# A change to a kernel

A Trainium2 kernel in raw Bass. Each change is traced through the code before it is run; then its result is given, and at the end why.

## The reference

~~~python
import numpy as np
import jax
import jax.numpy as jnp
def _softmax(x, axis=-1):
    return jax.nn.softmax(x, axis=axis)
def _gelu(x):
    return jax.nn.gelu(x, approximate=True)
def _silu(x):
    return jax.nn.silu(x)
def _sigmoid(x):
    return jax.nn.sigmoid(x)
def _layernorm(x, axis=-1, eps=1e-05):
    m = jnp.mean(x, axis=axis, keepdims=True)
    v = jnp.var(x, axis=axis, keepdims=True)
    return (x - m) / jnp.sqrt(v + eps)
def _scatter_add(tgt, idx, src, axis=0):
    return tgt.at[idx].add(src)
def _segment_sum(src, seg, n):
    return jax.ops.segment_sum(src, seg, n)
kernel_name = 'mk_macaron_d1_jaxref_r4_4d23a0'
def setup_inputs(seed: int=0):
    np.random.seed(seed)
    _w = jnp.asarray
    def _L0_attn_setup():
        import jax, jax.numpy as jnp
        import numpy as np
        EPS = 1e-08
        key = jax.random.key(seed)
        k0, k1, k2, k3 = jax.random.split(key, 4)
        B, S, D = (8, 512, 256)
        scale = 1.0 / np.sqrt(D)
        x = jax.random.normal(k0, (B, S, D), dtype=jnp.float32)
        Wq = jax.random.normal(k1, (D, D), dtype=jnp.float32) * scale
        Wk = jax.random.normal(k2, (D, D), dtype=jnp.float32) * scale
        Wv = jax.random.normal(k3, (D, D), dtype=jnp.float32) * scale
        return {'x': x, 'Wq': Wq, 'Wk': Wk, 'Wv': Wv}
    _L0_attn_in = _L0_attn_setup()
    def _L0_ffn_setup():
        import jax, jax.numpy as jnp
        import numpy as np
        D_MODEL = 256
        H_SHARED = 512
        H_ROUTED = 256
        N_EXPERTS = 8
        TOP_K = 2
        key = jax.random.key(seed)
        ks = jax.random.split(key, 8)
        B, T = (2, 512)
        sc_d = 1.0 / np.sqrt(D_MODEL)
        sc_hs = 1.0 / np.sqrt(H_SHARED)
        sc_hr = 1.0 / np.sqrt(H_ROUTED)
        return {'x': jax.random.normal(ks[0], (B, T, D_MODEL), dtype=jnp.float32), 'router_w': jax.random.normal(ks[1], (N_EXPERTS, D_MODEL), dtype=jnp.float32) * sc_d, 'router_bias': jnp.zeros((N_EXPERTS,), dtype=jnp.float32), 'sw1': jax.random.normal(ks[2], (D_MODEL, H_SHARED), dtype=jnp.float32) * sc_d, 'sw3': jax.random.normal(ks[3], (D_MODEL, H_SHARED), dtype=jnp.float32) * sc_d, 'sw2': jax.random.normal(ks[4], (H_SHARED, D_MODEL), dtype=jnp.float32) * sc_hs, 'ew1': jax.random.normal(ks[5], (N_EXPERTS, D_MODEL, H_ROUTED), dtype=jnp.float32) * sc_d, 'ew2': jax.random.normal(ks[6], (N_EXPERTS, H_ROUTED, D_MODEL), dtype=jnp.float32) * sc_hr}
    _L0_ffn_in = _L0_ffn_setup()
    _d = {'L0_attn_x': _L0_attn_in['x'], 'L0_attn_Wq': _L0_attn_in['Wq'], 'L0_attn_Wk': _L0_attn_in['Wk'], 'L0_attn_Wv': _L0_attn_in['Wv'], 'L0_ffn_router_w': _L0_ffn_in['router_w'], 'L0_ffn_router_bias': _L0_ffn_in['router_bias'], 'L0_ffn_sw1': _L0_ffn_in['sw1'], 'L0_ffn_sw3': _L0_ffn_in['sw3'], 'L0_ffn_sw2': _L0_ffn_in['sw2'], 'L0_ffn_ew1': _L0_ffn_in['ew1'], 'L0_ffn_ew2': _L0_ffn_in['ew2']}
    _x0 = _d['L0_attn_x']
    _d['L0_attn_x'] = jax.random.normal(jax.random.fold_in(jax.random.key(seed), 1), (8, 1024, 256), dtype=_x0.dtype)
    del _x0
    return _d
def reference(L0_attn_x, L0_attn_Wq, L0_attn_Wk, L0_attn_Wv, L0_ffn_router_w, L0_ffn_router_bias, L0_ffn_sw1, L0_ffn_sw3, L0_ffn_sw2, L0_ffn_ew1, L0_ffn_ew2):
    def _L0_attn_ref(x, Wq, Wk, Wv):
        import jax, jax.numpy as jnp
        import numpy as np
        EPS = 1e-08
        D = x.shape[-1]
        q = jnp.einsum('bsd,ed->bse', x, Wq)
        k = jnp.einsum('bsd,ed->bse', x, Wk)
        v = jnp.einsum('bsd,ed->bse', x, Wv)
        fk = jnp.fft.rfft(k, axis=-1)
        fk = fk / (jnp.abs(fk) + EPS)
        fq = jnp.fft.rfft(q, axis=-1)
        fq = fq / (jnp.abs(fq) + EPS)
        fv = jnp.fft.rfft(v, axis=-1)
        fkv = jnp.cumsum(fk * fv, axis=-2)
        values_hat = jnp.fft.irfft(fkv * jnp.conj(fq), n=D, axis=-1)
        return x + values_hat
    def _L0_ffn_ref(x, router_w, router_bias, sw1, sw3, sw2, ew1, ew2):
        import jax, jax.numpy as jnp
        import numpy as np
        D_MODEL = 256
        H_SHARED = 512
        H_ROUTED = 256
        N_EXPERTS = 8
        TOP_K = 2
        B, T, C = x.shape
        xf = x.reshape(-1, C)
        shared_out = jax.nn.silu(xf @ sw1) * (xf @ sw3) @ sw2
        s = jax.nn.sigmoid((xf @ router_w.T).astype(jnp.float32))
        sel_scores = s + router_bias.astype(jnp.float32)
        _, topk_idx = jax.lax.top_k(sel_scores, TOP_K)
        s_sel = jnp.take_along_axis(s, topk_idx, axis=1)
        denom = s_sel.sum(axis=1, keepdims=True)
        gates = jnp.where(denom > 1e-09, s_sel / (denom + 1e-09), 1.0 / TOP_K).astype(x.dtype)
        one_hot = jax.nn.one_hot(topk_idx, N_EXPERTS, dtype=x.dtype)
        comb = jnp.einsum('nke,nk->ne', one_hot, gates)
        h = jax.nn.gelu(jnp.einsum('nd,edh->neh', xf, ew1), approximate=False)
        y = jnp.einsum('neh,ehd->ned', h, ew2)
        routed_out = jnp.einsum('ned,ne->nd', y, comb)
        return (shared_out + routed_out).reshape(B, T, C)
    x = L0_attn_x
    x = x + 0.5 * _L0_ffn_ref(_layernorm(x, axis=-1), L0_ffn_router_w, L0_ffn_router_bias, L0_ffn_sw1, L0_ffn_sw3, L0_ffn_sw2, L0_ffn_ew1, L0_ffn_ew2)
    x = x + _L0_attn_ref(_layernorm(x, axis=-1), L0_attn_Wq, L0_attn_Wk, L0_attn_Wv)
    x = x + 0.5 * _L0_ffn_ref(_layernorm(x, axis=-1), L0_ffn_router_w, L0_ffn_router_bias, L0_ffn_sw1, L0_ffn_sw3, L0_ffn_sw2, L0_ffn_ew1, L0_ffn_ew2)
    return x
_drawn_inputs = setup_inputs
def setup_inputs(seed=0):
    import zlib
    import numpy as np
    out = dict(_drawn_inputs(seed))
    spreads = {'L0_ffn_router_bias': (0.0, 0.1)}
    factors = {}
    for name, (base, spread) in spreads.items():
        noise = np.random.default_rng([zlib.crc32(name.encode()), seed]).standard_normal(out[name].shape)
        drawn = base * np.exp(spread * noise) if base else spread * noise
        out[name] = jnp.asarray(drawn.astype(out[name].dtype))
    for name, factor in factors.items():
        out[name] = (out[name] * factor).astype(out[name].dtype)
    return out
~~~

## The kernel

This version passes the check below. Parts that the changes do not touch are left out, as marked.

~~~python
from contextlib import ExitStack
import numpy as np
import concourse.bass as bass
from concourse import mybir
F32 = mybir.dt.float32
F32R = mybir.dt.float32r
BF16 = mybir.dt.bfloat16
I32 = mybir.dt.int32
ALU = mybir.AluOpType
ACT = mybir.ActivationFunctionType
AX = mybir.AxisListType
P = 128
B, S, D = 8, 1024, 256
TOKENS = B * S
TILES = TOKENS // P
J = 4
CH = TILES // J
N = J * P
KD = D // P
FS = 512
M = FS // P
E, TOPK = 8, 2
HR = 256
CAP = TOKENS + P
ROW = D + 8
LISTS = TOPK * E
RB = TILES + E - 2
BLOCKS = TOPK * RB
PAIRS = BLOCKS // 2
HALF = PAIRS // 2
SPARE = E * P
RS = E * CAP + SPARE
TRASH = LISTS * P + TOPK * SPARE
TURNS = [(PAIRS - i + 3) // 4 for i in range(4)]
LN_EPS, FFT_EPS, GATE_EPS = 1e-5, 1e-8, 1e-9
NF = D // 2
NW = D + 2
DVE_A, DVE_T = 76, 43
C_ID, C_TRI, C_ONE, C_RESE, C_RESJ = 0, 128, 256, 384, 416
C_BASE, C_ONE8, C_THR, C_BLK, C_END = 480, 496, 504, 568, 568 + BLOCKS
def constants():
# ... lines 42 to 60 left out
    w[0] = 1.0 / D
    inv = np.concatenate([w * np.cos(ang.T), -w * np.sin(ang.T)]).astype(np.float32)
    tok = (p[:, None] + P * np.arange(TILES)[None, :]).astype(np.float32)
    fill = np.zeros((TRASH, ROW), np.float32)
    fill[:, D] = TOKENS + np.arange(TRASH)
    sign = ((1.0 - 2.0 * (np.arange(D) % 2)) / D).astype(np.float32).reshape(1, D)
    return {"c_main": c, "c_sign": sign, "c_fwd": fwd, "c_inv": inv, "c_tok": tok, "c_fill": fill}
class Tally:
    def __init__(self, eng, sem):
        self.eng, self.sem, self.n, self.reg = eng, sem, 0, 0
    def link(self, ins):
        self.n += 1
        ins.then_inc(self.sem, 1)
    def settle(self):
        self.eng.wait_ge(self.sem, self.reg + self.n)
def run_steps(eng, step, lo, a, b, hi, unroll, tally=None, per_turn=0):
    for s in range(lo, a):
        step(s, s % unroll, s // unroll)
    n0 = tally.n if tally else 0
    if b == a:
        for s in range(b, hi):
            step(s, s % unroll, s // unroll)
        return
    with eng.Fori(0, (b - a) // unroll) as i:
        if tally:
            tally.reg = i * per_turn
        for u in range(unroll):
            step(i * unroll + (a + u), (a + u) % unroll, i + a // unroll)
    if tally:
        assert tally.n - n0 == per_turn, (tally.n - n0, per_turn)
        tally.reg = 0
        tally.n = n0 + per_turn * ((b - a) // unroll)
    for s in range(b, hi):
        step(s, s % unroll, s // unroll)
def inside(c, n):
    return not isinstance(c, int) or 0 <= c < n
def atleast(eng, sem, value):
    if not isinstance(value, int) or value > 0:
        eng.wait_ge(sem, value)
def build(nc, x, wq, wk, wv, rw, rb, sw1, sw3, sw2, ew1, ew2, c_main, c_fwd, c_inv, c_tok, c_fill, c_sign, out):
    ctx = ExitStack()
    with ctx:
        def sb(name, shape, dt):
            return ctx.enter_context(nc.sbuf_tensor(name, shape, dt))
        def sem(name):
            return ctx.enter_context(nc.semaphore(name))
        lists = nc.dram_tensor("lists", (TOPK * RS, ROW), F32, kind="Internal").ap()
        sums = [nc.dram_tensor(f"sums{i}", (TOKENS + TRASH, D), F32, kind="Internal").ap() for i in range(2)]
        X = sb("X", [P, TILES, D], F32)
        EW = {(w, h): sb(f"ew{w}_{h}", [P, E * KD * HR], F32R) for w in (1, 2) for h in "hl"}
        cst = sb("cst", [P, C_END], F32)
        tok = sb("tok", [P, TILES], F32)
# ... lines 113 to 115 left out
        table = sb("table", [1, 2 * BLOCKS + LISTS], I32)
# ... lines 117 to 123 left out
        ident = cst[:, C_ID:C_ID + P]
# ... lines 125 to 130 left out
        def place(phase, name, shape, dt, at=None):
            size = int(np.prod(shape[1:])) * (2 if dt == BF16 else 4)
            if at is None:
                at = cursor.get(phase, 0)
                cursor[phase] = (at + size + 31) // 32 * 32
            where[name] = at
            assert at + size <= region_size, (phase, name, at + size, region_size)
            return nc.alloc_sbuf_tensor_at(f"{phase}_{name}", shape, dt, offset=region_at + at)
        where = {}
        SW = {(w, h): place("a", f"sw{w}{h}", [P, 2 * FS], F32R) for w in (1, 3, 2) for h in "hl"}
        RW = {h: place("a", f"rw{h}", [P, KD, E], F32R) for h in "hl"}
        rows = place("a", "rows", [P, 2, J, ROW], F32)
        XT = {h: place("a", f"xt{h}", [P, 2, KD, N], F32R) for h in "hl"}
        U = {h: place("a", f"u{h}", [P, M, N], F32R) for h in "hl"}
        gate_u = place("a", "gate_u", [P, 2, N], F32)
        prob = place("a", "prob", [P, J, E], F32)
        small = place("a", "small", [P, 15, J, E], F32)
        slots = place("a", "slots", [P, 2, 2, J], I32)
        inc_b = place("a", "inc_b", [P, 2, LISTS, J], BF16)
        raw_sw = {1: place("w", "raw_sw1", [P, 2 * FS], F32, where["rows"]),
# ... lines 151 to 156 left out
        XB = place("b", "xb", [P, 4, 2, ROW], F32)
        XBT = {h: place("b", f"xbt{h}", [P, 2, KD, 2, P], F32R) for h in "hl"}
        HB = place("b", "hb", [P, 2, 2, HR], F32)
        HT = {h: place("b", f"ht{h}", [P, 2, KD, 2, P], F32R) for h in "hl"}
        YB = place("b", "yb", [P, 4, 2, D], F32)
        goal = place("b", "goal", [P, 4, 2], I32)
        over = place("b", "over", [1, LISTS, TILES], F32)
        past = place("b", "past", [1, 2, BLOCKS, E], F32)
        line = place("b", "line", [1, 6, BLOCKS], F32)
        WF = {h: place("t", f"wf{h}", [P, KD, 3, NW], F32R) for h in "hl"}
        WI = {h: place("t", f"wi{h}", [P, 2, D], F32R) for h in "hl"}
        sign = place("t", "sign", [1, D], F32R)
        XN = place("t", "xn", [P, J, D], F32)
        XA = {h: place("t", f"xa{h}", [P, KD, N], F32R) for h in "hl"}
        FK = place("t", "fk", [P, 2, N], F32)
        PR = place("t", "pr", [P, 2, N], F32)
        FQ = place("t", "fq", [P, 2, N], F32)
        RN = place("t", "rn", [P, 2, N], F32)
        CUM = place("t", "cum", [P, 2, N], F32)
        ny = place("t", "ny", [P, 96], F32)
        PN = {h: place("t", f"pn{h}", [1, J, P], F32R) for h in "hl"}
        PQ = place("t", "pq", [P, 2, N], F32)
        PS = place("t", "ps", [P, 2, N], F32, where["rn"])
        KV = place("t", "kv", [P, 2, N], F32, where["fq"])
        VH = {h: place("t", f"vh{h}", [P, 2, N], F32R) for h in "hl"}
# ... lines 182 to 185 left out
        bank = ctx.enter_context(nc.psum_tensor("bank", [P, 8, 512], F32))
        def apart(eng):
            eng.sem_inc(s_passed, 1)
# ... lines 189 to 191 left out
        s_spare, s_mat, s_mps, s_mhi, s_mlo = sem("spare_rows"), sem("mat_in"), sem("mat_ps"), sem("mat_hi"), sem("mat_lo")
        s_x = [sem("x_in0"), sem("x_in1")]
        s_var, s_rstd = sem("var_ok"), sem("rstd_ok")
        s_xn, s_tps, s_xh, s_xl = sem("xn_ok"), sem("xt_ps"), sem("xt_h"), sem("xt_l")
        s_logit, s_prob, s_mask, s_rank, s_slot = (sem("logits"), sem("prob_ok"), sem("mask_ok"), sem("rank_ps"),
                                                   sem("slots_ok"))
        s_hps, s_sig, s_u, s_uh, s_ul = sem("h_ps"), sem("sig_ok"), sem("u_ok"), sem("u_hi"), sem("u_lo")
        s_ops, s_xout, s_scat, s_gated = sem("o_ps"), sem("x_out"), sem("scattered"), sem("gates_ok")
        s_table, s_tail = sem("table_ok"), sem("tail_rows")
        s_xb = [sem(f"xb_in{i}") for i in range(4)]
        s_bps, s_bh, s_bl, s_mm1, s_gelu = sem("xb_ps"), sem("xb_h"), sem("xb_l"), sem("h1_ps"), sem("gelu_ok")
        s_hT, s_hh, s_hl, s_yps, s_yok = sem("ht_ps"), sem("ht_h"), sem("ht_l"), sem("y_ps"), sem("y_ok")
        s_ysc = [sem(f"y_out{i}") for i in range(4)]
        s_txn, s_add, s_atp, s_ah, s_al = sem("a_xn"), sem("a_added"), sem("a_xt_ps"), sem("a_xt_h"), sem("a_xt_l")
# ... lines 206 to 209 left out
        s_nkv, s_nsum, s_npq, s_nt, s_nh, s_nl = (sem("nyq_kv"), sem("nyq_sum"), sem("nyq_pq"), sem("nyq_t"),
                                                  sem("nyq_h"), sem("nyq_l"))
        s_qinv, s_qn, s_ps, s_aps, s_aout = sem("q_inverse"), sem("q_norm"), sem("ps_ok"), sem("a_ps"), sem("a_out")
        s_base, s_store = sem("base_out"), sem("stored")
        s_dve, s_pool = sem("dve_chain"), sem("pool_chain")
        x_d = x.rearrange("b s d -> (b s) d").rearrange("(t p) d -> p t d", p=P)
        out_d = out.rearrange("b s d -> (b s) d").rearrange("(t p) d -> p t d", p=P)
        sums_d = [a[0:TOKENS, :].rearrange("(t p) d -> p t d", p=P) for a in sums]
        YW = [32 * n for n in TURNS]
        block = ctx.enter_context(nc.Block())
        @block.sync
        def _(sp):
            sp.dma_start(cst[:], c_main).then_inc(s_const, 16)
            sp.dma_start(tok[:], c_tok).then_inc(s_const, 16)
            def shared_weights():
                sp.dma_start(raw_rw[:], rw).then_inc(s_raw, 16)
# ... lines 226 to 233 left out
                sp.dma_start(raw_ew[i + 1][:].rearrange("p e k n -> p (e k) n"),
                             src.rearrange("e (k p) n -> p (e k) n", p=P)).then_inc(s_raw_e[i], 16)
            for r in range(TOPK):
                sp.dma_start(lists[r * RS + E * CAP:(r + 1) * RS, :],
                             c_fill[LISTS * P + r * SPARE:LISTS * P + (r + 1) * SPARE, :]).then_inc(s_spare, 16)
            for i in range(2):
                sp.dma_start(sums[i][TOKENS:TOKENS + TRASH, :], c_fill[:, 0:D]).then_inc(s_spare, 16)
            def load_x(c, par, half):
                atleast(sp, s_x[par], half * 16)
                sp.dma_start(X[:, bass.ds(c * J, J), :], x_d[:, bass.ds(c * J, J), :]).then_inc(s_x[par], 16)
            run_steps(sp, load_x, 0, 2, CH, CH, 2)
            def store_base(layer):
                def step(c, par, half):
                    sp.wait_ge(s_xout, c * 2 + (2 * CH * layer + 2))
                    sp.dma_start(sums_d[layer][:, bass.ds(c * J, J), :],
                                 X[:, bass.ds(c * J, J), :]).then_inc(s_base, 16)
                run_steps(sp, step, 0, 2, CH, CH, 2)
            def phase_b(layer):
                sp.wait_ge(s_table, layer + 1)
                for i in range(LISTS):
                    end = sp.value_load(table[0:1, 2 * BLOCKS + i:2 * BLOCKS + i + 1], min_val=0,
                                        max_val=(TOPK - 1) * RS + (E - 1) * CAP + TOKENS)
                    sp.dma_start(lists[bass.ds(end, P), :], c_fill[i * P:(i + 1) * P, :]).then_inc(s_tail, 16)
                sp.wait_ge(s_tail, LISTS * 16 * (layer + 1))
                sp.wait_ge(s_spare, 64)
                sp.wait_ge(s_scat, 2 * J * 16 * CH * (layer + 1))
                p0 = PAIRS * layer
                def step(n, slot, q):
                    atleast(sp, s_yok, n + (p0 - 3) if not isinstance(n, int) or n >= 4 else 0)
                    for blk in range(2):
                        row = sp.value_load(table[0:1, bass.ds(n * 2 + blk, 1)], min_val=0, max_val=TOPK * RS - P)
                        sp.dma_start(XB[:, slot, blk, :], lists[bass.ds(row, P), :]).then_inc(s_xb[slot], 16)
                run_steps(sp, step, 0, 4, PAIRS - 2, PAIRS, 4)
            def results_in(layer):
                for i in range(4):
                    sp.wait_ge(s_ysc[i], YW[i] * (layer + 1))
            store_base(0)
            phase_b(0)
            results_in(0)
            def load_sums(c, par, half):
                sp.wait_ge(s_x[par], half * 16 + 16 * CH // 2)
                sp.dma_start(X[:, bass.ds(c * J, J), :], sums_d[0][:, bass.ds(c * J, J), :]).then_inc(s_x[par], 16)
            run_steps(sp, load_sums, 0, 2, 2, 2, 2)
            for i, src in enumerate((wk, wv, wq)):
                sp.dma_start(raw_w[i][:], src.rearrange("(k p) n -> p k n", p=P)).then_inc(s_mat, 16)
# ... lines 279 to 281 left out
            run_steps(sp, load_sums, 2, 2, CH, CH, 2)
            sp.wait_ge(s_aout, 2 * CH)
            shared_weights()
            store_base(1)
            phase_b(1)
            results_in(1)
            for i in range(8):
                sp.dma_start(out_d[:, i * 8:(i + 1) * 8, :], sums_d[1][:, i * 8:(i + 1) * 8, :]).then_inc(s_store, 16)
            sp.wait_ge(s_store, 16 * 8)
        @block.gpsimd
        def _(pool):
            ch = Tally(pool, s_pool)
# ... lines 294 to 302 left out
            def phase_a(layer):
                g0, v0 = CH * layer, 2 * CH * layer
                def step(s, par, half):
                    if inside(s + 3, CH):
                        rstd_of(1 - par, s + (v0 + 4))
                    if inside(s + 1, CH):
                        c, g, q = s + 1, s + (g0 + 1), 1 - par
                        atleast(pool, s_scat, g * 128)
                        pool.wait_ge(s_xn, g + 1)
                        ch.link(pool.tensor_copy(rows[:, q, :, D:D + 1], tok[:, bass.ds(c * J, J)].unsqueeze(2)))
                        pool.wait_ge(s_gated, g + 1)
                        pool.wait_ge(s_slot, g + 1)
                        ch.settle()
                        apart(pool)
                        for k in range(TOPK):
                            for j in range(J):
                                pool.indirect_dma_start(
                                    out=lists, out_offset=bass.IndirectOffsetOnAxis(ap=slots[:, q, k, j:j + 1], axis=0),
                                    in_=rows[:, q, j, :], in_offset=None).then_inc(s_scat, 16)
                run_steps(pool, step, -3, 2, CH - 4, CH, 2, ch, 8)
            def phase_b(layer):
                def step(n, slot, q):
                    pool.wait_ge(s_yok, n + (PAIRS * layer + 1))
                    apart(pool)
                    for blk in range(2):
                        pool.indirect_dma_start(
                            out=sums[layer],
                            out_offset=bass.IndirectOffsetOnAxis(ap=goal[:, slot, blk:blk + 1], axis=0),
                            in_=YB[:, slot, blk, :], in_offset=None, compute_op=ALU.add).then_inc(s_ysc[slot], 16)
                pool.wait_ge(s_base, 16 * CH * (layer + 1))
                run_steps(pool, step, 0, 0, HALF - 3, HALF, 4)
                for i in range(4):
                    pool.wait_ge(s_ysc[i], YW[i] * layer + 32 * ((HALF - i + 3) // 4))
                run_steps(pool, step, HALF, HALF + 1, PAIRS - 2, PAIRS, 4)
            pool.wait_ge(s_small, 1)
            phase_a(0)
            phase_b(0)
            def attention(s, par, half):
                now, nxt = inside(s, CH), inside(s + 1, CH)
                if now:
# ... lines 343 to 362 left out
        def _(act):
            def copy(o, i):
                return act.activation(o, i, ACT.Copy)
            def shared_weights(layer):
                act.wait_ge(s_raw, 128 * (layer + 1))
                for w in (1, 3, 2):
                    copy(SW[w, "h"][:], raw_sw[w][:]).then_inc(s_whi, 1)
                act.wait_ge(s_rps, 2 * layer + 1)
                copy(RW["h"][:], bank[:, 7, 0:KD * E].rearrange("p (k e) -> p k e", k=KD)).then_inc(s_whi, 1)
            def phase_a(layer):
                g0, v0 = CH * layer, 2 * CH * layer
                def sigmoid_gate(s, m):
                    n = s * M + (g0 * M + m)
                    act.wait_ge(s_hps, n + 1)
                    atleast(act, s_ul, n - 1)
                    act.activation(gate_u[:, m % 2, :], bank[:, 2 + 2 * (m % 2), :], ACT.Sigmoid).then_inc(s_sig, 1)
# ... lines 379 to 384 left out
                def step(s, par, half):
# ... lines 386 to 389 left out
                        sigmoid_gate(s, 2)
                        high_u(s, 2)
                    if nxt:
                        act.wait_ge(s_logit, s + (g0 + 2))
                        atleast(act, s_gated, s + (g0 + 1))
                        act.activation(prob[:].rearrange("p j e -> p (j e)"), bank[:, 7, 0:J * E],
                                       ACT.Sigmoid).then_inc(s_prob, 1)
                    if now:
                        sigmoid_gate(s, 3)
                    if far:
                        act.wait_ge(s_rstd, s + (v0 + 3))
                        atleast(act, s_scat, s * 128 + 128 * (g0 + 1) if now else 128 * g0)
# ... lines 402 to 423 left out
            def phase_b(layer):
                p0 = PAIRS * layer
                def step(s, u, q):
                    par = u % 2
                    if inside(s - 1, PAIRS):
                        act.wait_ge(s_hT, s + p0)
                        copy(HT["h"][:, 1 - par].rearrange("p k b t -> p (k b t)"),
                             bank[:, 4 + 1 - par, :]).then_inc(s_hh, 1)
                    if inside(s + 1, PAIRS):
                        act.wait_ge(s_bps, s + (p0 + 2))
                        copy(XBT["h"][:, 1 - par].rearrange("p k b t -> p (k b t)"),
                             bank[:, 1 - par, :]).then_inc(s_bh, 1)
                    if inside(s, PAIRS):
                        act.wait_ge(s_mm1, s + (p0 + 1))
                        act.activation(HB[:, par].rearrange("p b n -> p (b n)"), bank[:, 2 + par, :],
                                       ACT.Gelu).then_inc(s_gelu, 1)
                run_steps(act, step, -1, 4, PAIRS - 6, PAIRS + 1, 4)
            def attention(s, par, half):
                now, nxt = inside(s, CH), inside(s + 1, CH)
                if now:
# ... lines 444 to 493 left out
        def _(pe):
            def three(o, a, b, first, last):
                pe.matmul(o, a("h"), b("h"), start=first, stop=False)
                pe.matmul(o, a("h"), b("l"), start=False, stop=False)
                return pe.matmul(o, a("l"), b("h"), start=False, stop=last)
# ... lines 499 to 507 left out
            def phase_a(layer):
# ... lines 509 to 518 left out
                def router(c, par):
                    g = c + g0
                    pe.wait_ge(s_xl, g + 1)
                    atleast(pe, s_slot, g)
                    for j in range(J):
                        for k in range(KD):
                            ins = three(bank[:, 7, j * E:(j + 1) * E], lambda h: XT[h][:, par, k, j * P:(j + 1) * P],
                                        lambda h: RW[h][:, k, :], k == 0, k == KD - 1)
                    ins.then_inc(s_logit, 1)
                def ranks(c, par):
                    g = c + g0
                    pe.wait_ge(s_mask, g + 1)
                    pe.matmul(bank[:, 7, 64:64 + J * LISTS], tri_b[:], inc_b[:, 0].rearrange("p e j -> p (e j)"),
                              start=True, stop=False)
                    pe.matmul(bank[:, 7, 64:64 + J * LISTS], ones_b[:], inc_b[:, 1].rearrange("p e j -> p (e j)"),
                              start=False, stop=True)
                    pe.matmul(bank[:, 7, 128:128 + LISTS], ones_b[:], inc_b[:, 1, :, J - 1], start=True,
                              stop=True).then_inc(s_rank, 1)
                def hidden(c, par, m):
                    n = c * M + (g0 * M + m)
                    atleast(pe, s_u, n - 1)
                    for w, o in ((1, 2 + 2 * (m % 2)), (3, 3 + 2 * (m % 2))):
                        for k in range(KD):
                            ins = three(bank[:, o, :], lambda h: SW[w, h][:, k * FS + m * P:k * FS + (m + 1) * P],
                                        lambda h: XT[h][:, par, k, :], k == 0, k == KD - 1)
                    ins.then_inc(s_hps, 1)
                def down(c, par, half):
                    g = c + g0
                    if half == 0:
                        pe.wait_ge(s_ul, g * M + M)
                        atleast(pe, s_xout, g * 2)
                    elif inside(c + 2, CH):
                        pe.wait_ge(s_xl, g + 3)
                    for i in range(2):
# ... lines 553 to 558 left out
                def step(s, par, half):
                    now, nxt, far = inside(s, CH), inside(s + 1, CH), inside(s + 2, CH)
                    if now:
                        hidden(s, par, 2)
                    if nxt:
                        router(s + 1, 1 - par)
                    if now:
                        hidden(s, par, 3)
                    if nxt:
                        hidden(s + 1, 1 - par, 0)
                        ranks(s + 1, 1 - par)
                        hidden(s + 1, 1 - par, 1)
                    if far:
                        transposes(s + 2, par)
                    if now:
                        down(s, par, 0)
                        down(s, par, 1)
# ... lines 576 to 707 left out
        def _(dve):
            ch = Tally(dve, s_dve)
            def low(o, v, h):
                return dve.tensor_tensor(o, v, h.bitcast(F32), ALU.subtract)
# ... lines 712 to 730 left out
            def phase_a(layer):
# ... lines 732 to 796 left out
                def places(c, par):
# ... lines 798 to 807 left out
                    ch.settle()
                    ch.link(dve.tensor_reduce(few[:, 8:8 + 2 * J].rearrange("p (k j) -> p k j", k=2), prod2, AX.X, ALU.add))
                    ch.settle()
                    dve.tensor_copy(slots[:, par], few[:, 8:8 + 2 * J].rearrange("p (k j) -> p k j",
                                                                                 k=2)).then_inc(s_slot, 1)
                def hidden(s, m):
                    n = s * M + (g0 * M + m)
                    gu = gate_u[:, m % 2, :]
                    dve.wait_ge(s_sig, n + 1)
                    ch.link(dve.tensor_tensor(gu, gu, bank[:, 2 + 2 * (m % 2), :], ALU.mult))
                    ch.settle()
                    dve.tensor_tensor(gu, gu, bank[:, 3 + 2 * (m % 2), :], ALU.mult).then_inc(s_u, 1)
                def low_u(s, m):
                    n = s * M + (g0 * M + m)
                    dve.wait_ge(s_uh, n + 1)
                    low(U["l"][:, m, :], gate_u[:, m % 2, :], U["h"][:, m, :]).then_inc(s_ul, 1)
                def step(s, par, half):
# ... lines 825 to 831 left out
                    if inside(s + 3, CH):
                        if layer == 0:
                            dve.wait_ge(s_x[1 - par], half * 16 + 32 + 16 * par)
                            apart(dve)
                        stats(s + 3, 1 - par)
                    if now:
                        low_u(s, 0)
                        low_u(s, 1)
                        hidden(s, 2)
                        low_u(s, 2)
                    if nxt:
                        route(s + 1)
                    if now:
                        hidden(s, 3)
                        low_u(s, 3)
                    if nxt:
                        hidden(s + 1, 0)
# ... lines 849 to 861 left out
            def block_table(layer):
# ... lines 863 to 896 left out
                dve.scalar_tensor_tensor(table[:, 0:BLOCKS], line[:, 3], float(CAP), line[:, 5],
                                         ALU.mult, ALU.add).then_inc(s_table, 1)
            def phase_b(layer):
                p0 = PAIRS * layer
                def step(s, u, q, r):
                    par = u % 2
                    flat = "p k b t -> p (k b t)"
                    if inside(s - 1, PAIRS):
                        dve.wait_ge(s_hh, s + p0)
                        low(HT["l"][:, 1 - par].rearrange(flat), bank[:, 5 - par, :],
                            HT["h"][:, 1 - par].rearrange(flat)).then_inc(s_hl, 1)
                    if inside(s + 1, PAIRS):
                        slot = (u + 1) % 4
                        turn = q if u < 3 else q + 1
                        atleast(dve, s_ysc[slot], turn * 32 + YW[slot] * layer)
                        dve.wait_ge(s_bh, s + (p0 + 2))
                        dve.tensor_copy(goal[:, slot, :], XB[:, slot, :, D])
                        low(XBT["l"][:, 1 - par].rearrange(flat), bank[:, 1 - par, :],
                            XBT["h"][:, 1 - par].rearrange(flat)).then_inc(s_bl, 1)
                    if inside(s - 1, PAIRS):
                        slot = (u + 3) % 4
                        dve.wait_ge(s_yps, s + p0)
                        for blk in range(2):
                            ins = dve.tensor_scalar(YB[:, slot, blk, :], bank[:, 7 - par, blk * D:(blk + 1) * D],
                                                    XB[:, slot, blk, D + 1 + r:D + 2 + r], None, ALU.mult)
                        ins.then_inc(s_yok, 1)
                run_steps(dve, lambda s, u, q: step(s, u, q, 0), -1, 4, HALF - 3, HALF + 1, 4)
                run_steps(dve, lambda s, u, q: step(s, u, q, 1), HALF + 1, HALF + 1, PAIRS - 6, PAIRS + 1, 4)
            def attention(s, par, half):
                now, nxt = inside(s, CH), inside(s + 1, CH)
                if nxt:
                    c = s + 1
                    dve.wait_ge(s_x[1 - par], half * 16 + 16 + 16 * CH // 2 + 16 * par)
                    apart(dve)
                    stats(c, 1 - par)
# ... lines 932 to 1035 left out
_INS = ["L0_attn_x", "L0_attn_Wq", "L0_attn_Wk", "L0_attn_Wv", "L0_ffn_router_w", "L0_ffn_router_bias", "L0_ffn_sw1",
        "L0_ffn_sw3", "L0_ffn_sw2", "L0_ffn_ew1", "L0_ffn_ew2"]
def kernel(**inputs):
# ... lines 1039 to 1043 left out
    args = {n: nc.dram_tensor(n, a.shape, mybir.dt.from_np(a.dtype), kind="ExternalInput").ap() for n, a in data.items()}
    out = nc.dram_tensor("out_0", (B, S, D), F32, kind="ExternalOutput").ap()
# ... lines 1046 to 1049 left out
~~~

## The check

Each version is built for the chip and then run in the instruction-level simulator with its race detector on. The run must end, and the outputs must be finite and agree with the reference within bounds. A version can fail by a data race, a semaphore race, a deadlock, NaN or inf, wrong values, a read of memory that it has not written, or a refusal by the build. The simulator fills memory that was never written with NaN and refuses most reads of bytes that still belong to an earlier tile.

## Change 1, to the kernel above

~~~diff
--- before.py
+++ after.py
@@ -28,14 +28,15 @@
 BLOCKS = TOPK * RB
 PAIRS = BLOCKS // 2
 HALF = PAIRS // 2
+LAG = 2
 SPARE = E * P
 RS = E * CAP + SPARE
-TRASH = LISTS * P + TOPK * SPARE
+NOWHERE = float(1 << 20)
 TURNS = [(PAIRS - i + 3) // 4 for i in range(4)]
 LN_EPS, FFT_EPS, GATE_EPS = 1e-5, 1e-8, 1e-9
 NF = D // 2
 NW = D + 2
-DVE_A, DVE_T = 76, 43
+DVE_A, DVE_T = 78, 43
 C_ID, C_TRI, C_ONE, C_RESE, C_RESJ = 0, 128, 256, 384, 416
 C_BASE, C_ONE8, C_THR, C_BLK, C_END = 480, 496, 504, 568, 568 + BLOCKS
 def constants():
@@ -61,8 +62,8 @@
     w[0] = 1.0 / D
     inv = np.concatenate([w * np.cos(ang.T), -w * np.sin(ang.T)]).astype(np.float32)
     tok = (p[:, None] + P * np.arange(TILES)[None, :]).astype(np.float32)
-    fill = np.zeros((TRASH, ROW), np.float32)
-    fill[:, D] = TOKENS + np.arange(TRASH)
+    fill = np.zeros((SPARE, ROW), np.float32)
+    fill[:, D] = fill[:, D + 3] = NOWHERE
     sign = ((1.0 - 2.0 * (np.arange(D) % 2)) / D).astype(np.float32).reshape(1, D)
     return {"c_main": c, "c_sign": sign, "c_fwd": fwd, "c_inv": inv, "c_tok": tok, "c_fill": fill}
 class Tally:
@@ -105,7 +106,8 @@
         def sem(name):
             return ctx.enter_context(nc.semaphore(name))
         lists = nc.dram_tensor("lists", (TOPK * RS, ROW), F32, kind="Internal").ap()
-        sums = [nc.dram_tensor(f"sums{i}", (TOKENS + TRASH, D), F32, kind="Internal").ap() for i in range(2)]
+        base = nc.dram_tensor("base", (TOPK * RS, D), F32, kind="Internal").ap()
+        sums = nc.dram_tensor("sums", (TOKENS, D), F32, kind="Internal").ap()
         X = sb("X", [P, TILES, D], F32)
         EW = {(w, h): sb(f"ew{w}_{h}", [P, E * KD * HR], F32R) for w in (1, 2) for h in "hl"}
         cst = sb("cst", [P, C_END], F32)
@@ -144,6 +146,7 @@
         U = {h: place("a", f"u{h}", [P, M, N], F32R) for h in "hl"}
         gate_u = place("a", "gate_u", [P, 2, N], F32)
         prob = place("a", "prob", [P, J, E], F32)
+        sig_t = place("a", "sig_t", [E, N], F32)
         small = place("a", "small", [P, 15, J, E], F32)
         slots = place("a", "slots", [P, 2, 2, J], I32)
         inc_b = place("a", "inc_b", [P, 2, LISTS, J], BF16)
@@ -159,6 +162,7 @@
         HB = place("b", "hb", [P, 2, 2, HR], F32)
         HT = {h: place("b", f"ht{h}", [P, 2, KD, 2, P], F32R) for h in "hl"}
         YB = place("b", "yb", [P, 4, 2, D], F32)
+        BB = place("b", "bb", [P, 4, 2, D], F32)
         goal = place("b", "goal", [P, 4, 2], I32)
         over = place("b", "over", [1, LISTS, TILES], F32)
         past = place("b", "past", [1, 2, BLOCKS, E], F32)
@@ -193,12 +197,14 @@
         s_x = [sem("x_in0"), sem("x_in1")]
         s_var, s_rstd = sem("var_ok"), sem("rstd_ok")
         s_xn, s_tps, s_xh, s_xl = sem("xn_ok"), sem("xt_ps"), sem("xt_h"), sem("xt_l")
+        s_rt, s_rsig = sem("router_ps"), sem("router_sig")
         s_logit, s_prob, s_mask, s_rank, s_slot = (sem("logits"), sem("prob_ok"), sem("mask_ok"), sem("rank_ps"),
                                                    sem("slots_ok"))
         s_hps, s_sig, s_u, s_uh, s_ul = sem("h_ps"), sem("sig_ok"), sem("u_ok"), sem("u_hi"), sem("u_lo")
         s_ops, s_xout, s_scat, s_gated = sem("o_ps"), sem("x_out"), sem("scattered"), sem("gates_ok")
         s_table, s_tail = sem("table_ok"), sem("tail_rows")
         s_xb = [sem(f"xb_in{i}") for i in range(4)]
+        s_bb = [sem(f"base_in{i}") for i in range(4)]
         s_bps, s_bh, s_bl, s_mm1, s_gelu = sem("xb_ps"), sem("xb_h"), sem("xb_l"), sem("h1_ps"), sem("gelu_ok")
         s_hT, s_hh, s_hl, s_yps, s_yok = sem("ht_ps"), sem("ht_h"), sem("ht_l"), sem("y_ps"), sem("y_ok")
         s_ysc = [sem(f"y_out{i}") for i in range(4)]
@@ -210,11 +216,11 @@
         s_nkv, s_nsum, s_npq, s_nt, s_nh, s_nl = (sem("nyq_kv"), sem("nyq_sum"), sem("nyq_pq"), sem("nyq_t"),
                                                   sem("nyq_h"), sem("nyq_l"))
         s_qinv, s_qn, s_ps, s_aps, s_aout = sem("q_inverse"), sem("q_norm"), sem("ps_ok"), sem("a_ps"), sem("a_out")
-        s_base, s_store = sem("base_out"), sem("stored")
+        s_base = sem("base_out")
         s_dve, s_pool = sem("dve_chain"), sem("pool_chain")
         x_d = x.rearrange("b s d -> (b s) d").rearrange("(t p) d -> p t d", p=P)
-        out_d = out.rearrange("b s d -> (b s) d").rearrange("(t p) d -> p t d", p=P)
-        sums_d = [a[0:TOKENS, :].rearrange("(t p) d -> p t d", p=P) for a in sums]
+        final = [sums, out.rearrange("b s d -> (b s) d")]
+        sums_d = sums.rearrange("(t p) d -> p t d", p=P)
         YW = [32 * n for n in TURNS]
         block = ctx.enter_context(nc.Block())
         @block.sync
@@ -234,45 +240,47 @@
                 sp.dma_start(raw_ew[i + 1][:].rearrange("p e k n -> p (e k) n"),
                              src.rearrange("e (k p) n -> p (e k) n", p=P)).then_inc(s_raw_e[i], 16)
             for r in range(TOPK):
-                sp.dma_start(lists[r * RS + E * CAP:(r + 1) * RS, :],
-                             c_fill[LISTS * P + r * SPARE:LISTS * P + (r + 1) * SPARE, :]).then_inc(s_spare, 16)
-            for i in range(2):
-                sp.dma_start(sums[i][TOKENS:TOKENS + TRASH, :], c_fill[:, 0:D]).then_inc(s_spare, 16)
+                sp.dma_start(lists[r * RS + E * CAP:(r + 1) * RS, :], c_fill).then_inc(s_spare, 16)
             def load_x(c, par, half):
                 atleast(sp, s_x[par], half * 16)
                 sp.dma_start(X[:, bass.ds(c * J, J), :], x_d[:, bass.ds(c * J, J), :]).then_inc(s_x[par], 16)
             run_steps(sp, load_x, 0, 2, CH, CH, 2)
-            def store_base(layer):
-                def step(c, par, half):
-                    sp.wait_ge(s_xout, c * 2 + (2 * CH * layer + 2))
-                    sp.dma_start(sums_d[layer][:, bass.ds(c * J, J), :],
-                                 X[:, bass.ds(c * J, J), :]).then_inc(s_base, 16)
-                run_steps(sp, step, 0, 2, CH, CH, 2)
             def phase_b(layer):
                 sp.wait_ge(s_table, layer + 1)
                 for i in range(LISTS):
                     end = sp.value_load(table[0:1, 2 * BLOCKS + i:2 * BLOCKS + i + 1], min_val=0,
                                         max_val=(TOPK - 1) * RS + (E - 1) * CAP + TOKENS)
-                    sp.dma_start(lists[bass.ds(end, P), :], c_fill[i * P:(i + 1) * P, :]).then_inc(s_tail, 16)
+                    sp.dma_start(lists[bass.ds(end, P), :], c_fill[0:P, :]).then_inc(s_tail, 16)
                 sp.wait_ge(s_tail, LISTS * 16 * (layer + 1))
-                sp.wait_ge(s_spare, 64)
+                sp.wait_ge(s_spare, 32)
                 sp.wait_ge(s_scat, 2 * J * 16 * CH * (layer + 1))
+                sp.wait_ge(s_base, J * 16 * CH * (layer + 1))
                 p0 = PAIRS * layer
+                def rows_of(n, blk):
+                    row = sp.value_load(table[0:1, bass.ds(n * 2 + blk, 1)], min_val=0, max_val=TOPK * RS - P)
+                    return bass.ds(row, P)
                 def step(n, slot, q):
-                    atleast(sp, s_yok, n + (p0 - 3) if not isinstance(n, int) or n >= 4 else 0)
-                    for blk in range(2):
-                        row = sp.value_load(table[0:1, bass.ds(n * 2 + blk, 1)], min_val=0, max_val=TOPK * RS - P)
-                        sp.dma_start(XB[:, slot, blk, :], lists[bass.ds(row, P), :]).then_inc(s_xb[slot], 16)
-                run_steps(sp, step, 0, 4, PAIRS - 2, PAIRS, 4)
+                    if inside(n, PAIRS):
+                        atleast(sp, s_yok, n + (p0 - 3) if not isinstance(n, int) or n >= 4 else 0)
+                        for blk in range(2):
+                            sp.dma_start(XB[:, slot, blk, :], lists[rows_of(n, blk), :]).then_inc(s_xb[slot], 16)
+                    if inside(n - LAG, PAIRS):
+                        if isinstance(n, int) and n == HALF + LAG:
+                            for i in range(4):
+                                sp.wait_ge(s_ysc[i], YW[i] * layer + 32 * ((HALF - i + 3) // 4))
+                        back = (slot - LAG) % 4
+                        for blk in range(2):
+                            sp.dma_start(BB[:, back, blk, :], base[rows_of(n - LAG, blk), :]).then_inc(s_bb[back], 16)
+                run_steps(sp, step, 0, 4, HALF - 3, HALF + LAG + 3, 4)
+                run_steps(sp, step, HALF + LAG + 3, HALF + LAG + 3, PAIRS - 2, PAIRS + LAG, 4)
             def results_in(layer):
                 for i in range(4):
                     sp.wait_ge(s_ysc[i], YW[i] * (layer + 1))
-            store_base(0)
             phase_b(0)
             results_in(0)
             def load_sums(c, par, half):
                 sp.wait_ge(s_x[par], half * 16 + 16 * CH // 2)
-                sp.dma_start(X[:, bass.ds(c * J, J), :], sums_d[0][:, bass.ds(c * J, J), :]).then_inc(s_x[par], 16)
+                sp.dma_start(X[:, bass.ds(c * J, J), :], sums_d[:, bass.ds(c * J, J), :]).then_inc(s_x[par], 16)
             run_steps(sp, load_sums, 0, 2, 2, 2, 2)
             for i, src in enumerate((wk, wv, wq)):
                 sp.dma_start(raw_w[i][:], src.rearrange("(k p) n -> p k n", p=P)).then_inc(s_mat, 16)
@@ -282,12 +290,8 @@
             run_steps(sp, load_sums, 2, 2, CH, CH, 2)
             sp.wait_ge(s_aout, 2 * CH)
             shared_weights()
-            store_base(1)
             phase_b(1)
             results_in(1)
-            for i in range(8):
-                sp.dma_start(out_d[:, i * 8:(i + 1) * 8, :], sums_d[1][:, i * 8:(i + 1) * 8, :]).then_inc(s_store, 16)
-            sp.wait_ge(s_store, 16 * 8)
         @block.gpsimd
         def _(pool):
             ch = Tally(pool, s_pool)
@@ -305,11 +309,19 @@
                 def step(s, par, half):
                     if inside(s + 3, CH):
                         rstd_of(1 - par, s + (v0 + 4))
+                    if inside(s - 1, CH):
+                        pool.wait_ge(s_xout, s * 2 + 2 * g0)
+                        apart(pool)
+                        for j in range(J):
+                            pool.indirect_dma_start(
+                                out=base, out_offset=bass.IndirectOffsetOnAxis(ap=slots[:, 1 - par, 0, j:j + 1], axis=0),
+                                in_=X[:, j, :],
+                                in_offset=None).then_inc(s_base, 16)
                     if inside(s + 1, CH):
                         c, g, q = s + 1, s + (g0 + 1), 1 - par
                         atleast(pool, s_scat, g * 128)
                         pool.wait_ge(s_xn, g + 1)
-                        ch.link(pool.tensor_copy(rows[:, q, :, D:D + 1], tok[:, bass.ds(c * J, J)].unsqueeze(2)))
+                        ch.link(pool.tensor_copy(rows[:, q, :, D + 3:D + 4], tok[:, bass.ds(c * J, J)].unsqueeze(2)))
                         pool.wait_ge(s_gated, g + 1)
                         pool.wait_ge(s_slot, g + 1)
                         ch.settle()
@@ -319,21 +331,18 @@
                                 pool.indirect_dma_start(
                                     out=lists, out_offset=bass.IndirectOffsetOnAxis(ap=slots[:, q, k, j:j + 1], axis=0),
                                     in_=rows[:, q, j, :], in_offset=None).then_inc(s_scat, 16)
-                run_steps(pool, step, -3, 2, CH - 4, CH, 2, ch, 8)
+                run_steps(pool, step, -3, 2, CH - 4, CH + 1, 2, ch, 8)
             def phase_b(layer):
-                def step(n, slot, q):
+                def step(n, slot, to, limit):
                     pool.wait_ge(s_yok, n + (PAIRS * layer + 1))
                     apart(pool)
                     for blk in range(2):
                         pool.indirect_dma_start(
-                            out=sums[layer],
-                            out_offset=bass.IndirectOffsetOnAxis(ap=goal[:, slot, blk:blk + 1], axis=0),
-                            in_=YB[:, slot, blk, :], in_offset=None, compute_op=ALU.add).then_inc(s_ysc[slot], 16)
-                pool.wait_ge(s_base, 16 * CH * (layer + 1))
-                run_steps(pool, step, 0, 0, HALF - 3, HALF, 4)
-                for i in range(4):
-                    pool.wait_ge(s_ysc[i], YW[i] * layer + 32 * ((HALF - i + 3) // 4))
-                run_steps(pool, step, HALF, HALF + 1, PAIRS - 2, PAIRS, 4)
+                            out=to, out_offset=bass.IndirectOffsetOnAxis(ap=goal[:, slot, blk:blk + 1], axis=0),
+                            in_=YB[:, slot, blk, :], in_offset=None, bounds_check=limit - 1,
+                            oob_is_err=False).then_inc(s_ysc[slot], 16)
+                run_steps(pool, lambda n, u, q: step(n, u, base, TOPK * RS), 0, 0, HALF - 3, HALF, 4)
+                run_steps(pool, lambda n, u, q: step(n, u, final[layer], TOKENS), HALF, HALF + 1, PAIRS - 2, PAIRS, 4)
             pool.wait_ge(s_small, 1)
             phase_a(0)
             phase_b(0)
@@ -390,12 +399,15 @@
                         sigmoid_gate(s, 2)
                         high_u(s, 2)
                     if nxt:
+                        act.wait_ge(s_rt, s + (g0 + 2))
+                        atleast(act, s_logit, s + (g0 + 1))
+                        act.activation(sig_t[:], bank[0:E, 6, :], ACT.Sigmoid).then_inc(s_rsig, 1)
+                    if now:
+                        sigmoid_gate(s, 3)
+                    if nxt:
                         act.wait_ge(s_logit, s + (g0 + 2))
                         atleast(act, s_gated, s + (g0 + 1))
-                        act.activation(prob[:].rearrange("p j e -> p (j e)"), bank[:, 7, 0:J * E],
-                                       ACT.Sigmoid).then_inc(s_prob, 1)
-                    if now:
-                        sigmoid_gate(s, 3)
+                        copy(prob[:].rearrange("p j e -> p (j e)"), bank[:, 7, 0:J * E]).then_inc(s_prob, 1)
                     if far:
                         act.wait_ge(s_rstd, s + (v0 + 3))
                         atleast(act, s_scat, s * 128 + 128 * (g0 + 1) if now else 128 * g0)
@@ -519,11 +531,18 @@
                 def router(c, par):
                     g = c + g0
                     pe.wait_ge(s_xl, g + 1)
+                    atleast(pe, s_xout, g * 2 - 3)
+                    for k in range(KD):
+                        ins = three(bank[0:E, 6, :], lambda h: RW[h][:, k, :], lambda h: XT[h][:, par, k, :],
+                                    k == 0, k == KD - 1)
+                    ins.then_inc(s_rt, 1)
+                def probabilities(c, par):
+                    g = c + g0
+                    pe.wait_ge(s_rsig, g + 1)
                     atleast(pe, s_slot, g)
+                    apart(pe)
                     for j in range(J):
-                        for k in range(KD):
-                            ins = three(bank[:, 7, j * E:(j + 1) * E], lambda h: XT[h][:, par, k, j * P:(j + 1) * P],
-                                        lambda h: RW[h][:, k, :], k == 0, k == KD - 1)
+                        ins = pe.transpose(bank[:, 7, j * E:(j + 1) * E], sig_t[:, j * P:(j + 1) * P], ident[0:E, 0:E])
                     ins.then_inc(s_logit, 1)
                 def ranks(c, par):
                     g = c + g0
@@ -546,6 +565,8 @@
                     g = c + g0
                     if half == 0:
                         pe.wait_ge(s_ul, g * M + M)
+                        if inside(c + 1, CH):
+                            pe.wait_ge(s_rsig, g + 2)
                         atleast(pe, s_xout, g * 2)
                     elif inside(c + 2, CH):
                         pe.wait_ge(s_xl, g + 3)
@@ -565,9 +586,10 @@
                     if now:
                         hidden(s, par, 3)
                     if nxt:
+                        probabilities(s + 1, 1 - par)
                         hidden(s + 1, 1 - par, 0)
+                        hidden(s + 1, 1 - par, 1)
                         ranks(s + 1, 1 - par)
-                        hidden(s + 1, 1 - par, 1)
                     if far:
                         transposes(s + 2, par)
                     if now:
@@ -808,6 +830,8 @@
                     ch.settle()
                     ch.link(dve.tensor_reduce(few[:, 8:8 + 2 * J].rearrange("p (k j) -> p k j", k=2), prod2, AX.X, ALU.add))
                     ch.settle()
+                    ch.link(dve.tensor_copy(rows[:, par, :, D], few[:, 8 + J:8 + 2 * J]))
+                    atleast(dve, s_base, (g - 1) * 64)
                     dve.tensor_copy(slots[:, par], few[:, 8:8 + 2 * J].rearrange("p (k j) -> p k j",
                                                                                  k=2)).then_inc(s_slot, 1)
                 def hidden(s, m):
@@ -839,10 +863,10 @@
                         low_u(s, 1)
                         hidden(s, 2)
                         low_u(s, 2)
+                        hidden(s, 3)
                     if nxt:
                         route(s + 1)
                     if now:
-                        hidden(s, 3)
                         low_u(s, 3)
                     if nxt:
                         hidden(s + 1, 0)
@@ -898,7 +922,7 @@
                                          ALU.mult, ALU.add).then_inc(s_table, 1)
             def phase_b(layer):
                 p0 = PAIRS * layer
-                def step(s, u, q, r):
+                def step(s, u, q, r_in, r):
                     par = u % 2
                     flat = "p k b t -> p (k b t)"
                     if inside(s - 1, PAIRS):
@@ -910,18 +934,21 @@
                         turn = q if u < 3 else q + 1
                         atleast(dve, s_ysc[slot], turn * 32 + YW[slot] * layer)
                         dve.wait_ge(s_bh, s + (p0 + 2))
-                        dve.tensor_copy(goal[:, slot, :], XB[:, slot, :, D])
+                        dve.tensor_copy(goal[:, slot, :], XB[:, slot, :, D + 3 * r_in])
                         low(XBT["l"][:, 1 - par].rearrange(flat), bank[:, 1 - par, :],
                             XBT["h"][:, 1 - par].rearrange(flat)).then_inc(s_bl, 1)
                     if inside(s - 1, PAIRS):
                         slot = (u + 3) % 4
+                        dve.wait_ge(s_bb[slot], (q if u else q - 1) * 32 + (YW[slot] * layer + 32))
                         dve.wait_ge(s_yps, s + p0)
                         for blk in range(2):
-                            ins = dve.tensor_scalar(YB[:, slot, blk, :], bank[:, 7 - par, blk * D:(blk + 1) * D],
-                                                    XB[:, slot, blk, D + 1 + r:D + 2 + r], None, ALU.mult)
+                            ins = dve.scalar_tensor_tensor(YB[:, slot, blk, :], bank[:, 7 - par, blk * D:(blk + 1) * D],
+                                                           XB[:, slot, blk, D + 1 + r:D + 2 + r], BB[:, slot, blk, :],
+                                                           ALU.mult, ALU.add)
                         ins.then_inc(s_yok, 1)
-                run_steps(dve, lambda s, u, q: step(s, u, q, 0), -1, 4, HALF - 3, HALF + 1, 4)
-                run_steps(dve, lambda s, u, q: step(s, u, q, 1), HALF + 1, HALF + 1, PAIRS - 6, PAIRS + 1, 4)
+                run_steps(dve, lambda s, u, q: step(s, u, q, 0, 0), -1, 4, HALF - 3, HALF - 1, 4)
+                run_steps(dve, lambda s, u, q: step(s, u, q, 1, 0), HALF - 1, HALF + 1, HALF + 1, HALF + 1, 4)
+                run_steps(dve, lambda s, u, q: step(s, u, q, 1, 1), HALF + 1, HALF + 1, PAIRS - 6, PAIRS + 1, 4)
             def attention(s, par, half):
                 now, nxt = inside(s, CH), inside(s + 1, CH)
                 if nxt:
~~~

### Trace

1. The hunks, in order.
   - Constants: `LAG = 2`, `TRASH` goes, `NOWHERE = 1<<20`, `DVE_A` 76 to 78. `c_fill` becomes SPARE rows with NOWHERE in columns D and D+3.
   - DRAM: `base` has (TOPK*RS, D); `sums` becomes one tensor of TOKENS rows.
   - SBUF: `sig_t` in phase a and `BB` in phase b. Semaphores `s_rt`, `s_rsig` and `s_bb` arrive, `s_store` goes, `final` arrives, and `sums_d` is redefined.
   - SP: `store_base` and the output copy go. `step` also loads `BB` from `base`, two pairs late.
   - Pool: phase a scatters `X` into `base` by `slots[..., 0, ...]`, and token numbers move to column D+3. Phase b uses plain scatters with a bounds check.
   - ACT: the sigmoid of bank 6 goes into `sig_t`, and bank 7 is copied to `prob`.
   - PE: the router writes `bank[0:E, 6, :]`, `probabilities` transposes into bank 7, and `ranks` follows `hidden(s+1, 1)`.
   - DVE: column D of `rows` gets the second slot, there is a wait on `s_base`, and `hidden(s, 3)` moves before `route`. Phase b adds `BB`.

2. Data flow intended. A token has a k=0 slot and a k=1 slot. Its x should enter `base` at the k=0 slot. Round 0 reads that row, adds gate times y and writes `base` at the k=1 slot, held in column D. Round 1 reads there and writes `final[layer]` at the token in column D+3. RS = 8*8320+1024 = 67584, so slots stay below 135168. They are exact in fp32 and below NOWHERE = 1048576. Padding rows therefore exceed both limits and are skipped by `oob_is_err=False`.

3. Source of the base rows. The new copy is `out=base`, offset `slots[:, 1 - par, 0, j:j + 1]`, `in_=X[:, j, :]`. `X` is `[P, TILES, D]`, TILES = 64, and a chunk holds J = 4 tiles.
   - s=1: the wait is `s_xout >= 2` and chunk 0 has slots parity 0. The sources are tiles 0 to 3, which is right.
   - s=2: the wait is `s_xout >= 4` and chunk 1 has slots parity 1. The sources are again tiles 0 to 3, where chunk 1 owns tiles 4 to 7.
   - s=9: the slots are chunk 8's, whose tiles are 32 to 35. The sources are 0 to 3.
   - s=16: the slots are chunk 15's, whose tiles are 60 to 63. The sources are 0 to 3.

   Could another line supply the chunk? The removed `store_base` read `X[:, bass.ds(c * J, J), :]`, and nothing printed replaces it. Fifteen of sixteen chunks get the residual and shared output of chunk 0. The values are finite, in bounds and wrong.

4. Is that read a race? Chunk 0 is finished at `s_xout >= 2`, and the later waits are larger. The next printed writer of tiles 0 to 3 is `load_sums`. It follows `phase_b(0)`, which waits `s_base >= J*16*CH` = 1024, all sixteen chunks. Layer 1 waits from 2+32 = 34. Ordered.

5. Slots reuse. `places(c)` waits `s_base >= (g-1)*64`, which is every base scatter through chunk g-2, the last user of that parity. For chunk 2 Pool must reach s=1, which needs `s_xout >= 2`, from the start of DVE's step 1, ahead of `places(2)`. DVE is then in step 1, so no cycle closes. `stats(s + 3)` also precedes `route`, so Pool's `rstd_of` is fed.

6. DVE chain count. One `ch.link` per chunk and two chunks per turn give 76+2 = 78. Moving `hidden(s, 3)` changes no count. The copy into `rows` column D precedes the `s_slot` increment on the same engine, and Pool waits for `s_slot` before scattering. The Trainium skill gives VectorE's queue as strict FIFO. Columns written by the omitted `gate` cannot be checked.

7. Bank 6. `router(c)` writes it after `s_xout >= 2g-3`, so the first half of chunk g-2 has been evacuated. `down` half 0 waits `s_rsig >= g+2`, so ACT has read chunk g+1's logits. The bank choice in `down` is left out, but these waits match half 0 in bank 6. Shapes: [128,8] against [128,512] gives [8,512], one full bank, with `start` only on k=0.

8. Transpose. `sig_t[:, j*P:(j+1)*P]` is [8,128] and the identity is [8,8], giving [128,8] in bank 7, fp32 in and out. PE waits `s_rsig`. ACT rewrites `sig_t` only after `s_logit >= s+g0+1`, which is the previous chunk's transposes. The guard `s_slot >= g` keeps bank 7 from being overwritten while DVE reads earlier ranks.

9. Cycle check on the moved ranks. `hidden(s+1, 1)` has n = 4s+5 and waits `s_u >= 4s+4`, DVE's `hidden(s, 3)`. DVE now issues that before `route(s+1)` and before `places(s+1)`, which is what waits for `s_rank`. ACT issues `sigmoid_gate(s, 3)` before waiting for `s_logit`. The first trip s=-1 waits for 0 and skips. No cycle.

10. SP phase b. PAIRS = 70, HALF = 35. The first call has head 0..3, loop 4..31, tail 32..39. The second has loop 40..67, tail 68..71. The integer n == 37 falls in the first tail and waits for slot turns 9, 9, 9, 8, which sum to 35. Pair 34 needs `XB` through pair 36 and `BB` of 34, issued at n=36, so the wait can be met. `BB` for pair n-2 reuses the buffer of pair n-6, while `s_yok >= n-3` covers pairs through n-4.

11. DVE phase b. At s, pair s-1 waits `s_bb` for turn (s-1)//4 plus one: s=4 gives (1-1)*32+32 = 32, s=5 gives 64 for pair 4's second use of slot 0. The calls split at s=34 (goal for pair 35 from column D+3) and s=36 (gate for pair 35 from D+2). Both agree with HALF. `scalar_tensor_tensor` has one PSUM tensor, one SBUF tensor and a [P,1] scalar, which is legal.

12. Padding in `base`. List tails and spare blocks are filled in `lists` but not in `base`, so `BB` can hold NaN for those partitions. Does it spread? The add is per partition and their goal is NOWHERE, so `bounds_check` drops the row before either destination. Whether the run objects to the intermediate NaN is not shown by the code, so this remains a possible earlier stop.

13. Space. Phase a sums to 74432 bytes, phase b to 61760. `X`, `EW`, `cst`, `tok` and `table` take 135344. Together with phase a that is 209776 of about 212992. The omitted tensors and `region_size` prevent a full total. No overflow follows from the printed lines.

14. Weighing. The fault certain on every schedule is `in_=X[:, j, :]`: chunks 1 to 15 take the base rows of chunk 0 in both layers, so the outputs are far off at the comparison. NaN from unwritten padding rows of `base` would be met earlier if it counts, but it is dropped before any output and is only possible. The space total is open. The forecast is finite, wrong values.

Verdict before the run: it gives wrong values (chance of passing: 3 in 100).

### Result

The version produced NaN or inf.

~~~text
NonfiniteError: base has 31488 nan elements, 96.09375%
~~~

## Trying a fix

Step 12 names the fault: `BB` loads read padding rows of `base` that nothing fills. The message's 31488 of 32768 elements are 123 of 128 rows in a block. Tails and spares need zeros, as in `lists`; step 3's source, `X[:, j, :]`, needs the chunk's tile.

~~~diff
--- before.py
+++ after.py
@@ -242,4 +242,5 @@
             for r in range(TOPK):
                 sp.dma_start(lists[r * RS + E * CAP:(r + 1) * RS, :], c_fill).then_inc(s_spare, 16)
+                sp.dma_start(base[r * RS + E * CAP:(r + 1) * RS, :], c_fill[:, 0:D]).then_inc(s_spare, 16)
             def load_x(c, par, half):
                 atleast(sp, s_x[par], half * 16)
@@ -252,6 +253,7 @@
                                         max_val=(TOPK - 1) * RS + (E - 1) * CAP + TOKENS)
                     sp.dma_start(lists[bass.ds(end, P), :], c_fill[0:P, :]).then_inc(s_tail, 16)
-                sp.wait_ge(s_tail, LISTS * 16 * (layer + 1))
-                sp.wait_ge(s_spare, 32)
+                    sp.dma_start(base[bass.ds(end, P), :], c_fill[0:P, 0:D]).then_inc(s_tail, 16)
+                sp.wait_ge(s_tail, 2 * LISTS * 16 * (layer + 1))
+                sp.wait_ge(s_spare, 64)
                 sp.wait_ge(s_scat, 2 * J * 16 * CH * (layer + 1))
                 sp.wait_ge(s_base, J * 16 * CH * (layer + 1))
@@ -316,5 +318,5 @@
                             pool.indirect_dma_start(
                                 out=base, out_offset=bass.IndirectOffsetOnAxis(ap=slots[:, 1 - par, 0, j:j + 1], axis=0),
-                                in_=X[:, j, :],
+                                in_=X[:, bass.ds(s * J + (j - J), 1), :].rearrange("p o d -> p (o d)"),
                                 in_offset=None).then_inc(s_base, 16)
                     if inside(s + 1, CH):
~~~

Every partial block now reads zeros behind its list's end, and spare blocks read zeros too. SP waits for 1024 and 2048 on `s_tail` and 64 on `s_spare` before the first `BB` load. Chunk s-1 reads tiles 4(s-1) to 4(s-1)+3, whose `s_xout` wait already fits. The new risk is the register-held source offset, with its `rearrange`, in an indirect DMA; left-out lines may hide another fault. A pass is likely. Chance of passing: 80 in 100.

The patched version stopped with an error in the simulator.

~~~text
ValueError: Unsupported input/output APs
~~~

### A second try, on top of the first

The run shows no NaN message, but it stopped before outputs, so it does not prove that fault cured. The first patch fell short in the form of its accesses. The message names no instruction. Two forms were new: `in_=X[:, bass.ds(s * J + (j - J), 1), :]`, rearranged, gives an indirect DMA a register-held source offset, and the `base` tail copy pairs a register-held destination with rows of D cut from rows of ROW. The first is the likely culprit; the second is possible. A repair must keep the right tiles and zeros in forms that the kernel already uses. With a and b of `run_steps` equal, every Pool step has an integer s, and `X` takes a plain index. The tails can copy whole contiguous rows of the spare zeros in `base`, once `s_spare` is 64.

~~~diff
--- before.py
+++ after.py
@@ -249,11 +249,11 @@
             def phase_b(layer):
                 sp.wait_ge(s_table, layer + 1)
+                sp.wait_ge(s_spare, 64)
                 for i in range(LISTS):
                     end = sp.value_load(table[0:1, 2 * BLOCKS + i:2 * BLOCKS + i + 1], min_val=0,
                                         max_val=(TOPK - 1) * RS + (E - 1) * CAP + TOKENS)
                     sp.dma_start(lists[bass.ds(end, P), :], c_fill[0:P, :]).then_inc(s_tail, 16)
-                    sp.dma_start(base[bass.ds(end, P), :], c_fill[0:P, 0:D]).then_inc(s_tail, 16)
+                    sp.dma_start(base[bass.ds(end, P), :], base[E * CAP:E * CAP + P, :]).then_inc(s_tail, 16)
                 sp.wait_ge(s_tail, 2 * LISTS * 16 * (layer + 1))
-                sp.wait_ge(s_spare, 64)
                 sp.wait_ge(s_scat, 2 * J * 16 * CH * (layer + 1))
                 sp.wait_ge(s_base, J * 16 * CH * (layer + 1))
@@ -318,5 +318,5 @@
                             pool.indirect_dma_start(
                                 out=base, out_offset=bass.IndirectOffsetOnAxis(ap=slots[:, 1 - par, 0, j:j + 1], axis=0),
-                                in_=X[:, bass.ds(s * J + (j - J), 1), :].rearrange("p o d -> p (o d)"),
+                                in_=X[:, (s - 1) * J + j, :],
                                 in_offset=None).then_inc(s_base, 16)
                     if inside(s + 1, CH):
@@ -334,5 +334,5 @@
                                     out=lists, out_offset=bass.IndirectOffsetOnAxis(ap=slots[:, q, k, j:j + 1], axis=0),
                                     in_=rows[:, q, j, :], in_offset=None).then_inc(s_scat, 16)
-                run_steps(pool, step, -3, 2, CH - 4, CH + 1, 2, ch, 8)
+                run_steps(pool, step, -3, CH + 1, CH + 1, CH + 1, 2, ch, 8)
             def phase_b(layer):
                 def step(n, slot, to, limit):
~~~

Both unfamiliar access forms go. Pool's steps from -3 to CH run with integers, so `Tally` counts the same links with `reg` at 0, and step s reads tiles 4(s-1) to 4(s-1)+3. The spare rows of `base` are zero before a tail copies them, and padding goals never reach them. The open risks are a longer instruction stream, an access rule met elsewhere, and a fault in left-out lines that the earlier stops hid. Chance of passing: 77 in 100.

The patched version passed the check.

The pass confirms the zeroed rows together with the new source; neither was tested alone, and nothing ran on a chip. Pool's phase a gives up its runtime loop, and the tails now wait for `s_spare`. Which access form was refused stays unproven. "SP waits for 1024 and 2048" is false: 2*16*16 gives 512, then 1024. "every Pool step has an integer s" holds for phase a only.

## Why change 1 failed

The check decides: memory never written holds NaN, and a load of it counts even where the result is dropped later. A chip would load stale rows, and by the code drop the results. So the zero fill satisfies the check and changes no output row; the new source is the part of the patch that mends the values. Before the change the tails of `lists`, its spare rows and the trash rows of `sums` were all filled, and there was no `base` to load. `store_base` took each chunk's own tiles of `X`.

The trace in hindsight. Step 12 found the place and left it open, although the check's text names it: a version can fail by a read of memory that it has not written, and such memory is filled with NaN. Every list whose length is not a multiple of 128 gives such a block, so "only possible" in step 14 was wrong, and so was its forecast of finite values: the load comes long before the comparison of outputs.

Step 3 is a real second fault by the code, but it would be met only at that comparison. No run reached the comparison with it in place; the patched version mends it by giving each chunk its own tiles.

Step 6 leans on strict FIFO to have the column D copy complete before `s_slot`. The Trainium skill warns, for VectorE, that the DRAIN is not a visibility fence, but that is said of two VectorE ops with no semaphore between; here the `s_slot` increment is on a later compute instruction of the same engine and Pool waits for it, so that closing holds. The patched version leaves those lines as they were and passed.

To carry over. When a change adds a DRAM buffer filled by scatter and read back in whole blocks, list who writes the padding rows of every block. Under a checker that poisons unwritten memory, rank such a load by when it runs, even if its result is later discarded.
